# A change to a kernel

A Trainium2 kernel in raw Bass. Each change is traced through the code before it is run; then its result is given, and at the end why.

## The inputs

The reference program's inputs, by name, type and shape:

~~~text
x: float32 [16, 256, 128]
ctx_1024: float32 [16, 1601, 128]
L0_attn_Wq: float32 [128, 128]
L0_attn_bq: float32 [128]
L0_attn_Wk: float32 [128, 128]
L0_attn_bk: float32 [128]
L0_attn_Wv: float32 [128, 128]
L0_attn_bv: float32 [128]
L0_attn_Wo: float32 [128, 128]
L0_attn_bo: float32 [128]
L0_xattn_prefix_k: float32 [10, 128]
L0_xattn_prefix_v: float32 [10, 128]
L0_ffn_wg: float32 [64, 128]
L0_ffn_shared_w1: float32 [768, 128]
L0_ffn_shared_w2: float32 [128, 384]
L0_ffn_expert_w1: float32 [64, 768, 128]
L0_ffn_expert_w2: float32 [64, 128, 384]
~~~

## The kernel

This version passes the check below. Parts that the changes do not touch are left out, as marked.

~~~python
from contextlib import ExitStack
import numpy as np
import concourse.bass as bass
from concourse import mybir
F32 = mybir.dt.float32
BF16 = mybir.dt.bfloat16
I32 = mybir.dt.int32
ALU = mybir.AluOpType
ACT = mybir.ActivationFunctionType
AX = mybir.AxisListType
P = 128
BATCHES, SEQ, DIM = 16, 256, 128
TOKENS = BATCHES * SEQ
TILES = TOKENS // P
CTX, PREFIX = 1601, 10
KEYS = CTX + PREFIX
# ... lines 17 to 19 left out
EXPERTS, TOPK, CAP, FFN = 64, 8, 160, 384
FCH = FFN // P
SLOTS = EXPERTS * CAP
HALF = CAP // 2
SPARE = CAP
# ... lines 25 to 51 stand in the diff
def wait(eng, sem, value):
    if isinstance(value, int) and value <= 0:
        return
    eng.wait_ge(sem, value)
def wait_apart(eng, met, sem, value):
    if isinstance(value, int):
        return wait(eng, sem, value)
    value = eng.to_reg(value)
    eng.wait_ge(met, 1)
    eng.wait_ge(sem, value)
class Chain:
    def __init__(self, eng, sem, item, per):
        self.eng, self.sem, self.base, self.per, self.n = eng, sem, item * per, per, 0
    def __call__(self, instruction, met=None):
        instruction.then_inc(self.sem, 1)
        self.n += 1
        self.need(self.n, met)
    def mark(self, instruction):
        instruction.then_inc(self.sem, 1)
        self.n += 1
        return self.n
    def need(self, n, met=None):
        if met is not None:
            wait_apart(self.eng, met, self.sem, self.base + n)
        else:
            self.eng.wait_ge(self.sem, self.base + n)
    def end(self):
        assert self.n == self.per, (self.n, self.per)
def decoder_layer(nc, x, ctxT, ctxN, preT, preV, wqkvo, bcol, bo, wgT, sw, ew, cst, out):
# ... lines 81 to 83 left out
    with es:
        def sb(name, shape, dt=F32):
            return es.enter_context(nc.sbuf_tensor(name, shape, dt))
        def sem(name):
            return es.enter_context(nc.semaphore(name))
        X = sb("X", [P, TILES, DIM])
        x3T = sb("x3T", [P, TOKENS])
        C = sb("C", [P, C_END])
        ident = C[:, C_ID:C_ID + P]
        W = sb("W", [P, 6, DIM])
        bias = sb("bias", [P, 5])
# ... lines 95 to 127 stand in the diff
        q2T = sb("q2T", [P, 2, P])
        mx = sb("mx", [P, 2, 4])
# ... lines 130 to 136 left out
        vv3 = sb("vv3", [P, 2])
        vh3 = sb("vh3", [P, 2])
# ... lines 139 to 144 stand in the diff
        gsum = sb("gsum", [P, 2])
        top = sb("top", [P, 2, TOPK])
        left = sb("left", [P, 2, EXPERTS])
        tsum = sb("tsum", [P, 2])
        mask = sb("mask", [P, 2, EXPERTS], BF16)
        before = sb("before", [P, 2, EXPERTS], BF16)
# ... lines 151 to 161 left out
        er = sb("er", [HALF, STEP, 2, ROW])
        tok4 = sb("tok4", [HALF, STEP, 2])
        gate4 = sb("gate4", [HALF, STEP, 2])
        xeT = sb("xeT", [P, 2, CAP])
        sil4 = sb("sil4", [P, 2, FCH * CAP])
        g4 = sb("g4", [P, 2, FCH * CAP])
# ... lines 168 to 176 stand in the diff
        a_x = sem("a_x")
        a_stats = sem("a_stats")
        a_rstd = sem("a_rstd")
# ... lines 180 to 201 stand in the diff
        a_norm2 = sem("a_norm2")
        k_in = [sem("k_in0"), sem("k_in1")]
# ... lines 204 to 228 left out
        b_scat = [sem(f"b_scat{i}") for i in range(STEP)]
# ... lines 230 to 238 left out
        r_in = [sem(f"r_in{i}") for i in range(STEP)]
        e_xTp = sem("e_xTp")
        e_xT = sem("e_xT")
# ... lines 242 to 251 left out
        def tile_of(t):
            return X[:, bass.ds(t, 1), :].rearrange("p a c -> p (a c)")
# ... lines 254 to 269 stand in the diff
            def load_ctx(b, p, after):
                if after:
                    sp.wait_ge(b_sc, 4 * (b - 1))
                sp.dma_start(KT[:, p, 0:CTX], ctxT[b]).then_inc(k_in[p], 16)
                if after:
                    sp.wait_ge(b_pv, 2 * (b - 1))
# ... lines 276 to 303 left out
            ov = out[0:TOKENS, :].rearrange("(n p) c -> p n c", p=P)
            with sp.Fori(0, TOKENS // BANK // 2) as k:
                for p in range(2):
# ... lines 307 to 313 stand in the diff
                for i in range(STEP):
                    load_expert(k * STEP + i, i, True)
                    sp.wait_ge(e_xTp, (k - 1) * STEP + i + 1)
                    sp.wait_ge(e_row, (k - 1) * STEP + i + 1)
                    load_rows(k * STEP + i, i)
        @block.gpsimd
        def _(pool):
            last_slot, last_row = pool.to_reg(SLOTS - 1), pool.to_reg(TOKENS + SPARE - 1)
            pool.memset(ones[:, :], 1.0)
            pool.memset(mhalf[:, :], -0.5).then_inc(a_norm2, 1)
            pool.memset(before[:, :, :], 0.0).then_inc(s_poolc, 1)
            pool.memset(blank[:, :, :], 0.0).then_inc(s_poolc, 1)
            pool.wait_ge(s_poolc, 2)
# ... lines 327 to 357 stand in the diff
                    pool.indirect_dma_start(slots, bass.IndirectOffsetOnAxis(ap=idx[:, r, k:k + 1], axis=0),
                                            rows[:, r, :], None, bounds_check=last_slot, oob_is_err=False)\
                        .then_inc(b_scat[r], 16)
            def period(t, r, k, lo, hi):
# ... lines 362 to 368 stand in the diff
                wait_apart(pool, s_blank, e_y, e + 1)
                for h in range(2):
# ... lines 371 to 382 left out
            for p in range(2):
                pool.wait_ge(e_add[p], 32 * (EXPERTS // 2))
            pool.dma_start(out[0:TOKENS, :].rearrange("(p r) c -> p (r c)", p=P),
                           acc1[0:TOKENS, :].rearrange("(p r) c -> p (r c)", p=P),
                           accum_op=ALU.add, max_dma_last_dim=4096).then_inc(f_add, 16)
# ... lines 388 to 456 stand in the diff
                if lo <= 0 <= hi:
                    wait(pe, b_q2T, t + 1)
# ... lines 459 to 461 left out
                    for i in range(4):
                        c0, c1 = i * BANK, min(KEYS, (i + 1) * BANK)
                        last = mm(ps[:, i, 0:c1 - c0], q2T[:, p, :], KT[:, batch, c0:c1], start=True, stop=True)
                        if i % 2:
                            last.then_inc(b_sc, 1)
                def transposed(gr):
# ... lines 468 to 474 left out
                    for n in range(4 * gr, min(KCH, 4 * gr + 4)):
                        w = P if n < KCH - 1 else KLAST
                        last = tr(ps[0:w, 4 + gr % 2, (n % 4) * P:(n % 4 + 1) * P], pe2[:, o, n * P:n * P + w], ident)
# ... lines 478 to 508 left out
                if lo <= 2 <= hi:
                    wait(pe, b_x3n, t - 1)
                    wait(pe, b_rkd, t - 2)
                    tr(ps[:, 7, 0:P], rows[:, (r + 2) % STEP, 0:DIM], ident).then_inc(b_x3Tp, 1)
                if lo <= 1 <= hi:
                    wait(pe, b_pTd, 2 * t)
                    values(8, KCH).then_inc(b_pv, 1)
# ... lines 516 to 526 stand in the diff
                        pe.wait_ge(d_g, 3 * c - FCH + j + 1)
                    for bank, f, s in ((3 + j, FFN + j * P, d_gate), (j, j * P, d_up)):
                        mm(ps[:, bank, :], SW[:, f:f + P], x3T[:, bass.ds(c * BANK, BANK)],
                           start=True, stop=True).then_inc(s, 1)
            def down3(c, p):
# ... lines 532 to 534 left out
                for i in range(4):
                    for j in range(FCH):
                        last = mm(ps[:, 6 + p, i * P:(i + 1) * P], g3[:, p, j, i * P:(i + 1) * P],
                                  SW[:, 2 * FFN + j * DIM:2 * FFN + (j + 1) * DIM],
                                  start=(j == 0), stop=(j == FCH - 1))
                last.then_inc(d_y, 1)
            pe.wait_ge(b_x3T, TILES)
            pe.wait_ge(b_lexp, TILES)
            pe.wait_ge(b_rkd, TILES)
# ... lines 544 to 553 stand in the diff
                if lo <= 0 <= hi:
                    pe.wait_ge(e_xT, e + 1)
# ... lines 556 to 558 left out
                    for f0, bank in ((FFN, 3), (0, 1)):
                        for j in range(FCH):
# ... lines 561 to 566 stand in the diff
                        pe.wait_ge(e_yT, e - 1)
                    w = EWT[:, (i - 1) % STEP, 2 * FFN:]
                    for j in range(FCH):
                        last = mm(ps[:, 5, 0:CAP], w[:, j * DIM:(j + 1) * DIM], g4[:, 1 - p, j * CAP:(j + 1) * CAP],
                                  start=(j == 0), stop=(j == FCH - 1))
                    last.then_inc(e_yTp, 1)
                if lo <= 2 <= hi:
                    pe.wait_ge(e_yT, e - 1)
                    if not (isinstance(e, int) and e < 3):
                        pe.wait_ge(e_y, e - 2)
# ... lines 577 to 626 stand in the diff
                                   scale=rs2[:, bass.ds(t + 1, 1)]).then_inc(b_q2n, 1)
                if lo <= 1 <= hi:
                    for gr, s in ((0, b_pTa), (1, b_pTb)):
                        wait(act, b_pTp, 4 * (t - 1) + gr + 1)
                        wait(act, b_pv, t - 2)
                        act.activation(pT[:, o, gr * BANK:(gr + 1) * BANK], ps[:, 4 + gr, :], ACT.Copy).then_inc(s, 1)
                if lo <= 0 <= hi:
                    wait(act, b_max, t + 1)
                    wait(act, b_pTp, 4 * (t - 1))
                    act.activation(pe2[:, p, :], ps[:, 0:4, :].rearrange("p a b -> p (a b)")[:, 0:KEYS], ACT.Exp,
                                   bias=nmx[:, p:p + 1], accum_out=sm2[:, r:r + 1]).then_inc(b_exp, 1)
                if lo <= -1 <= hi:
                    wait(act, b_q2Tp, t + 2)
                    act.activation(q2T[:, o, :], ps[:, 4, 0:P], ACT.Copy).then_inc(b_q2T, 1)
                if lo <= 2 <= hi:
# ... lines 642 to 649 stand in the diff
                    if not (isinstance(c, int) and c == 0):
                        act.wait_ge(d_g, 3 * c - FCH + j + 1)
# ... lines 652 to 655 left out
            def step(e, i, k, lo, hi):
                p = i % 2
# ... lines 658 to 752 stand in the diff
                x3, rt, sl, mc = Chain(dve, c_x3, t - 2, 12), Chain(dve, c_rt, t - 3, 5), \
                    Chain(dve, c_sl, t - 3, 2), Chain(dve, c_mx, t, 2)
                row2, row3 = (r + 2) % STEP, (r + 1) % STEP
# ... lines 756 to 815 left out
                if third:
                    rt.need(n_sum)
                    dve.reciprocal(tsum[:, o:o + 1], tsum[:, o:o + 1]).then_inc(b_wsum, 1)
# ... lines 819 to 825 stand in the diff
                    wait(dve, b_wsum, t - 2)
                    dve.tensor_scalar(rows[:, row3, DIM:DIM + EXPERTS], gt[:, o, :], tsum[:, o:o + 1], None, ALU.mult)
# ... lines 828 to 859 left out
                if last:
                    wait(dve, b_pTp, 4 * (t - 1) + 4)
                    dve.tensor_copy(pT[0:KLAST, o, 3 * BANK:3 * BANK + P], ps[0:KLAST, 5, 0:P]).then_inc(b_pTd, 1)
# ... lines 863 to 869 stand in the diff
                    dve.wait_ge(d_up, 3 * c + j + 1)
                    if not (isinstance(c, int) and c < 2):
                        dve.wait_ge(d_y, c - 1)
                    dve.tensor_tensor(g3[:, p, j, :], sil3[:, j, :], ps[:, j, :], ALU.mult).then_inc(d_g, 1)
# ... lines 874 to 882 left out
            def two3(k):
                for p in range(2):
                    mul3(2 * k + p, p)
                    c = 2 * k + p - 1
                    dve.wait_ge(d_y, c + 1)
                    wait(dve, d_st[1 - p], 16 * (k - 1 + p))
                    dve.tensor_tensor(o3[:, 1 - p, :, :].rearrange("p a c -> p (a c)"), ps[:, 7 - p, :],
                                      X[:, bass.ds(4 * c, 4), :].rearrange("p a c -> p (a c)"), ALU.add)\
                        .then_inc(d_o, 1)
# ... lines 892 to 895 left out
            def step(e, i, k, lo, hi):
                p = i % 2
                if lo <= 0 <= hi:
                    dve.wait_ge(e_sil, e + 1)
                    dve.wait_ge(e_h, 2 * e + 2)
                    if not (isinstance(e, int) and e < 2):
                        dve.wait_ge(e_yTp, e - 1)
                    dve.tensor_tensor(g4[:, p, :], sil4[:, p, :], ps[:, 1 + p, 0:FCH * CAP], ALU.mult).then_inc(e_g, 1)
                if lo <= 2 <= hi:
                    i2 = (i + 2) % STEP
                    dve.wait_ge(e_yp, e - 1)
                    dve.wait_ge(e_row, e - 1)
                    gate = gate4[:, i2, :].unsqueeze(2).to_broadcast([HALF, 2, DIM])
                    dve.tensor_tensor(yr[:, i2, :, :], ps[0:HALF, 6, 0:2 * DIM].rearrange("p (h c) -> p h c", h=2),
                                      gate, ALU.mult).then_inc(e_y, 1)
                if lo <= 0 <= hi:
                    if not (isinstance(e, int) and e < STEP):
                        dve.wait_ge(e_add[p], 32 * (2 * k + i // 2 - 1))
                    dve.wait_ge(r_in[i], 16 * (k + 1))
# ... lines 915 to 939 stand in the diff
    import concourse.bacc as bacc
# ... lines 941 to 948 left out
        return lay(np.concatenate([a, b], axis=-1))
# ... lines 950 to 952 left out
    bq, bk, bv, bo = (np.asarray(w) for w in (L0_attn_bq, L0_attn_bk, L0_attn_bv, L0_attn_bo))
# ... lines 954 to 973 left out
~~~

## The check

Each version is built for the chip and then run in the instruction-level simulator with its race detector on. The run must end, and the outputs must be finite and agree with the reference within bounds. A version can fail by a data race, a semaphore race, a deadlock, NaN or inf, wrong values, a read of memory that it has not written, or a refusal by the build. The simulator fills memory that was never written with NaN and refuses most reads of bytes that still belong to an earlier tile. The race detector takes semaphore waits and drains, with what follows from them, as order. Queue order serves between TensorE's matmuls and transposes, except in the row-tile case below; on another engine it does not order a compute instruction's write after an earlier compute instruction's read, whatever the distance. It also counts as data races, when nothing orders them, two engines on one PSUM bank and 32-partition quadrant, reads included; two matmuls from different row tiles of one tiling mode into one bank and quadrant; and two Pool instructions in which different Q7 cores both read or both write the same 16 partitions, the cores being counted from each operand's start partition. A wait on an engine's compute instruction covers its earlier compute instructions. Most reads of SBUF or PSUM bytes last written under another tensor's name are refused, padding included.

## Change 1, to the kernel above

~~~diff
--- before.py
+++ after.py
@@ -25,27 +25,26 @@
 ZROWS = 76
 ROW = DIM + EXPERTS + 1
 EPS = 1e-5
-GROUP = 4
 STEP = 4
 BANK = 512
 CHOSEN = 16384
 FLOAT_EPS = float(np.finfo(np.float32).eps)
 FAR = 1.0e6
 EW = 2 * FFN + FCH * DIM
-C_ID, C_COS, C_SIN, C_MASK = 0, 128, 384, 640
-C_TRI, C_BASE, C_END = 1024, 1152, 1216
+C_ID, C_MASK, C_TRI, C_BASE = 0, P, 2 * P, 3 * P
+C_COS = C_BASE + EXPERTS
+C_SIN = C_COS + 2 * SEQ
+C_END = C_SIN + 2 * SEQ
 def constants():
     c = np.zeros((P, C_END), np.float32)
     c[:, C_ID:C_ID + P] = np.eye(P)
     inv = (1.0 / np.float32(10000.0) ** (np.arange(0, DIM, 2, dtype=np.float32) / np.float32(DIM))).astype(np.float32)
     ang = np.repeat(np.arange(SEQ, dtype=np.float32)[:, None] * inv[None, :], 2, axis=-1)
     sign = np.where(np.arange(DIM) % 2 == 0, -1.0, 1.0).astype(np.float32)
-    c[:, C_COS:C_COS + SEQ] = np.cos(ang).T
-    c[:, C_SIN:C_SIN + SEQ] = np.sin(ang).T * sign[:, None]
-    q = np.arange(P)[:, None]
-    far = np.float32(-1e30)
-    c[:, C_MASK:C_MASK + P] = np.where(np.arange(P)[None] <= q, 0, far)
-    c[:, C_MASK + 2 * P:C_MASK + 3 * P] = c[:, C_MASK:C_MASK + P]
+    for w, scale in enumerate((np.float32(DIM) ** -0.5, 1.0)):
+        c[:, C_COS + w * SEQ:C_COS + (w + 1) * SEQ] = np.cos(ang).T * scale
+        c[:, C_SIN + w * SEQ:C_SIN + (w + 1) * SEQ] = np.sin(ang).T * sign[:, None] * scale
+    c[:, C_MASK:C_MASK + P] = np.where(np.arange(P)[None] <= np.arange(P)[:, None], 0, np.float32(-1e30))
     c[:, C_TRI:C_TRI + P] = np.arange(P)[:, None] < np.arange(P)[None]
     c[:, C_BASE:C_BASE + EXPERTS] = np.arange(EXPERTS) * CAP + 1
     return c
@@ -95,33 +94,35 @@
         bo_all = sb("bo_all", [P, DIM])
         WG = sb("WG", [P, EXPERTS])
         SW = sb("SW", [P, EW])
-        mhalf = sb("mhalf", [P, 2 * GROUP])
+        mhalf = sb("mhalf", [P, 2 * STEP])
         tri = sb("tri", [P, P], BF16)
         ones = sb("ones", [P, P], BF16)
-        turn = sb("turn", [P, 1], BF16)
         chosen = sb("chosen", [P, P], BF16)
-        st1 = sb("st1", [P, 2 * GROUP, 6])
-        mv1 = sb("mv1", [P, 2 * GROUP, 2])
-        rs1 = sb("rs1", [P, 2 * GROUP])
-        vv1 = sb("vv1", [P, 2 * GROUP])
-        xn = sb("xn", [P, 2 * GROUP, DIM])
-        xnT = sb("xnT", [P, GROUP, SEQ])
+        maskb = sb("maskb", [P, P], BF16)
+        identb = sb("identb", [P, P], BF16)
+        st1 = sb("st1", [P, 4, 6])
+        mv1 = sb("mv1", [P, 4, 2])
+        rs1 = sb("rs1", [P, 4])
+        vv1 = sb("vv1", [P, 4])
+        bv_all = sb("bv_all", [P, P])
+        xn = sb("xn", [P, 4, DIM])
+        xnT = sb("xnT", [P, 2, SEQ])
         rc = sb("rc", [P, 2, 2 * SEQ])
         rsn = sb("rsn", [P, 2, 2 * SEQ])
-        qk = sb("qk", [P, GROUP, 2 * SEQ])
-        v1 = sb("v1", [P, GROUP, SEQ])
-        pr = sb("pr", [P, GROUP, 3 * P])
-        nm1 = sb("nm1", [P, GROUP, 2])
-        sm1 = sb("sm1", [P, GROUP, 2])
-        ri1 = sb("ri1", [P, GROUP, 2])
-        prT = sb("prT", [P, GROUP, 3 * P])
-        oT = sb("oT", [P, GROUP, SEQ])
+        qk = sb("qk", [P, 2, 2 * SEQ])
+        v1 = sb("v1", [P, STEP, SEQ])
+        pr = sb("pr", [P, 2, 3 * P])
+        nm1 = sb("nm1", [P, 2, 2])
+        sm1 = sb("sm1", [P, STEP, 2])
+        ri1 = sb("ri1", [P, STEP, 2])
+        prT = sb("prT", [P, 2, 3 * P])
+        oT = sb("oT", [P, 2, SEQ])
         KT = sb("KT", [P, 2, KEYS])
         V = sb("V", [P, 2, KCH, DIM])
-        st2 = sb("st2", [P, 2 * GROUP, 6])
-        mv2 = sb("mv2", [P, 2 * GROUP, 2])
-        vv2 = sb("vv2", [P, 2 * GROUP])
-        ms2 = sb("ms2", [P, 2 * GROUP])
+        st2 = sb("st2", [P, 2 * STEP, 6])
+        mv2 = sb("mv2", [P, 2 * STEP, 2])
+        vv2 = sb("vv2", [P, 2 * STEP])
+        ms2 = sb("ms2", [P, 2 * STEP])
         rs2 = sb("rs2", [P, TILES])
         nm2 = sb("nm2", [P, TILES])
         q2n = sb("q2n", [P, 2, DIM])
@@ -139,6 +140,7 @@
         ra3 = sb("ra3", [P, 2])
         rs3 = sb("rs3", [P, 2])
         rows = sb("rows", [P, STEP, ROW])
+        tok0 = sb("tok0", [P, STEP])
         x3s = sb("x3s", [P, 2, P])
         nlm = sb("nlm", [P, 2])
         gt = sb("gt", [P, 2, EXPERTS])
@@ -168,9 +170,14 @@
         yT = sb("yT", [P, 2, CAP])
         yr = sb("yr", [HALF, STEP, 2, DIM])
         ps = es.enter_context(nc.psum_tensor("ps", [P, 8, BANK], F32))
-        s_const = sem("s_const")
+        s_x0 = sem("s_x0")
+        s_x1 = sem("s_x1")
+        s_attn = sem("s_attn")
+        s_ffn = sem("s_ffn")
+        s_bvw = sem("s_bvw")
         s_kvfix = sem("s_kvfix")
         s_blank = sem("s_blank")
+        s_tok0 = sem("s_tok0")
         s_fill = sem("s_fill")
         s_ready = sem("s_ready")
         s_poolc = sem("s_poolc")
@@ -180,22 +187,22 @@
         a_xn = sem("a_xn")
         a_xnTp = sem("a_xnTp")
         a_xnT = sem("a_xnT")
-        a_qkv = sem("a_qkv")
+        a_qkp = sem("a_qkp")
+        a_vp = sem("a_vp")
         a_rope = sem("a_rope")
         a_qk = sem("a_qk")
         a_v = sem("a_v")
         a_sc = sem("a_sc")
         a_max = sem("a_max")
         a_exp = sem("a_exp")
-        a_prob = sem("a_prob")
+        a_ri = sem("a_ri")
         a_prTp = sem("a_prTp")
         a_prT = sem("a_prT")
         a_oTp = sem("a_oTp")
         a_oT = sem("a_oT")
         a_outp = sem("a_outp")
         a_x1 = sem("a_x1")
-        a_c1, a_c2, a_c3, a_c4 = sem("a_c1"), sem("a_c2"), sem("a_c3"), sem("a_c4")
-        a_turn = sem("a_turn")
+        a_c1, a_c2 = sem("a_c1"), sem("a_c2")
         a_stats2 = sem("a_stats2")
         a_neg2 = sem("a_neg2")
         a_rstd2 = sem("a_rstd2")
@@ -254,16 +261,16 @@
         block = es.enter_context(nc.Block())
         @block.sync
         def _(sp):
-            half = TILES // 2
             xt = x.rearrange("(n p) c -> p n c", p=P)
-            sp.dma_start(X[:, 0:8, :], xt[:, 0:8, :]).then_inc(s_const, 16)
-            sp.dma_start(C[:, :], cst).then_inc(s_const, 16)
-            sp.dma_start(W[:, :, :], wqkvo).then_inc(s_const, 16)
-            sp.dma_start(bias[:, :], bcol).then_inc(s_const, 16)
-            sp.dma_start(bo_all[:, :], bo.to_broadcast([P, DIM])).then_inc(s_const, 16)
-            sp.dma_start(X[:, 8:TILES, :], xt[:, 8:TILES, :]).then_inc(s_const, 16)
-            sp.dma_start(WG[:, :], wgT).then_inc(s_const, 16)
-            sp.dma_start(SW[:, :], sw).then_inc(s_const, 16)
+            first = 2 * STEP
+            sp.dma_start(X[:, 0:first, :], xt[:, 0:first, :]).then_inc(s_x0, 16)
+            sp.dma_start(C[:, :], cst).then_inc(s_attn, 16)
+            sp.dma_start(W[:, :, :], wqkvo).then_inc(s_attn, 16)
+            sp.dma_start(bias[:, :], bcol).then_inc(s_attn, 16)
+            sp.dma_start(bo_all[:, :], bo.to_broadcast([P, DIM])).then_inc(s_attn, 16)
+            sp.dma_start(X[:, first:TILES, :], xt[:, first:TILES, :]).then_inc(s_x1, 16)
+            sp.dma_start(WG[:, :], wgT).then_inc(s_ffn, 16)
+            sp.dma_start(SW[:, :], sw).then_inc(s_ffn, 16)
             for p in range(2):
                 sp.dma_start(KT[:, p, CTX:KEYS], preT).then_inc(s_kvfix, 16)
                 sp.dma_start(V[CLAST:KLAST, p, KCH - 1, :], preV).then_inc(s_kvfix, 16)
@@ -307,7 +314,7 @@
                     sp.wait_ge(d_o, 2 * k + p + 1)
                     sp.dma_start(ov[:, bass.ds(8 * k + 4 * p, 4), :], o3[:, p, :, :]).then_inc(d_st[p], 16)
             for i in range(STEP):
-                sp.wait_ge(b_scat[i], 16 * TOPK * TILES // STEP)
+                sp.wait_ge(b_scat[i], 16 * (TOPK * TILES // STEP + 1))
             for i in range(STEP):
                 load_rows(i, i)
             with sp.Fori(1, EXPERTS // STEP) as k:
@@ -327,31 +334,37 @@
             pool.iota(blank[:, :, ROW - 1:ROW].bitcast(I32), pattern=[[HALF, 2], [0, 1]], base=TOKENS,
                       channel_multiplier=1).then_inc(s_blank, 1)
             for i in range(STEP):
-                pool.iota(rows[:, i, ROW - 1:ROW].bitcast(I32), pattern=[[0, 1]], base=P * (i - STEP),
-                          channel_multiplier=1).then_inc(s_poolc, 1)
-            pool.wait_ge(s_const, 8 * 16)
-            with pool.Fori(0, BATCHES // GROUP) as g:
-                for j in range(GROUP):
-                    b = g * GROUP + j
-                    pool.wait_ge(a_stats, b + 1)
-                    pool.tensor_tensor(rs1[:, 2 * j:2 * j + 2], vv1[:, 2 * j:2 * j + 2], mhalf[:, 0:2], ALU.pow)\
-                        .then_inc(a_rstd, 1)
-                for j in range(GROUP):
-                    b = g * GROUP + j
-                    pool.wait_ge(a_xn, b + 1)
-                    xb = X[:, bass.ds(2 * b, 2), :]
+                pool.iota(tok0[:, i:i + 1].bitcast(I32), pattern=[[0, 1]], base=P * (i - STEP),
+                          channel_multiplier=1).then_inc(s_tok0, 1)
+            pool.wait_ge(s_tok0, STEP)
+            for i in range(STEP):
+                pool.dma_start(rows[:, i, ROW - 1:ROW], tok0[:, i:i + 1]).then_inc(b_scat[i], 16)
+            def period(b, r, k, lo, hi):
+                if lo <= -2:
+                    n = 2 * (r % 2)
+                    pool.wait_ge(a_stats, b + 3)
+                    pool.tensor_tensor(rs1[:, n:n + 2], vv1[:, n:n + 2], mhalf[:, 0:2], ALU.pow).then_inc(a_rstd, 1)
+                if lo <= -1 <= hi:
+                    if isinstance(b, int) and b == -1:
+                        pool.wait_ge(s_bvw, 3)
+                    pool.wait_ge(a_xn, b + 2)
+                    xb = X[:, bass.ds(2 * (b + 1), 2), :]
                     pool.tensor_tensor(xb, xb, bo_all[:, :].unsqueeze(1).to_broadcast([P, 2, DIM]), ALU.add)\
                         .then_inc(a_x, 1)
-                    pool.wait_ge(a_rope, b + 1)
-                    pool.tensor_tensor(qk[:, j, :], rc[:, j % 2, :], rsn[:, j % 2, :], ALU.add).then_inc(a_qk, 1)
-                wait_apart(pool, s_blank, a_stats2, GROUP * (g + 1))
-                pool.tensor_scalar(ms2[:, :], mv2[:, :, 0], -1.0, None, ALU.mult).then_inc(a_neg2, 1)
-                rs = rs2[:, bass.ds(2 * GROUP * g, 2 * GROUP)]
-                pool.tensor_tensor(rs, vv2[:, :], mhalf[:, :], ALU.pow).then_inc(a_rstd2, 1)
-                pool.wait_ge(a_neg2, g + 1)
-                pool.wait_ge(a_rstd2, g + 1)
-                pool.tensor_tensor(nm2[:, bass.ds(2 * GROUP * g, 2 * GROUP)], ms2[:, :], rs, ALU.mult)\
-                    .then_inc(a_norm2, 1)
+                if lo <= 0 <= hi:
+                    pool.wait_ge(a_rope, 2 * b + 2)
+                    wait(pool, a_sc, b - 1)
+                    pool.tensor_tensor(qk[:, r % 2, :], rc[:, r % 2, :], rsn[:, r % 2, :], ALU.add).then_inc(a_qk, 1)
+                if r == STEP - 1 and lo <= 4 <= hi:
+                    wait_apart(pool, s_blank, a_stats2, b - 3)
+                    pool.tensor_scalar(ms2[:, :], mv2[:, :, 0], -1.0, None, ALU.mult).then_inc(a_neg2, 1)
+                    rs = rs2[:, bass.ds(2 * (b - 7), 2 * STEP)]
+                    pool.tensor_tensor(rs, vv2[:, :], mhalf[:, :], ALU.pow).then_inc(a_rstd2, 1)
+                    pool.wait_ge(a_neg2, k)
+                    pool.wait_ge(a_rstd2, k)
+                    pool.tensor_tensor(nm2[:, bass.ds(2 * (b - 7), 2 * STEP)], ms2[:, :], rs, ALU.mult)\
+                        .then_inc(a_norm2, 1)
+            periods(pool, period, BATCHES, 2, 4)
             def scatter(t, r, ks):
                 wait_apart(pool, s_blank, b_idx, t + 1)
                 for k in ks:
@@ -362,7 +375,7 @@
                 if lo <= 3 <= hi:
                     scatter(t - 3, (r + 1) % STEP, range(TOPK))
             pool.wait_ge(s_fill, 64)
-            periods(pool, period)
+            periods(pool, period, TILES, 1, 3)
             def add(e, i, k):
                 if not (isinstance(e, int) and e < 2):
                     pool.wait_ge(e_add[i % 2], 32 * (2 * k + i // 2))
@@ -388,69 +401,67 @@
             pool.wait_ge(f_add, 16)
         @block.tensor
         def _(pe):
-            pe.wait_ge(s_const, 8 * 16)
+            pe.wait_ge(s_attn, 4 * 16)
             mm, tr = pe.matmul, pe.transpose
-            with pe.Fori(0, BATCHES // GROUP) as g:
-                for j in range(GROUP):
-                    b = g * GROUP + j
-                    pe.wait_ge(a_xn, b + 1)
-                    if j < 2:
-                        if j == 0:
-                            pe.wait_ge(a_turn, g + 1)
-                    else:
-                        pe.wait_ge(a_xnT, b - 1)
-                    tr(ps[:, j % 2, 0:P], xn[:, 2 * j, :], ident)
-                    tr(ps[:, j % 2, P:2 * P], xn[:, 2 * j + 1, :], ident).then_inc(a_xnTp, 1)
-                for j in range(GROUP):
-                    b = g * GROUP + j
+            pe.wait_ge(s_bvw, 1)
+            mm(ps[:, 6, 0:DIM], bv_all[:, :], W[:, 5, :], start=True, stop=True).then_inc(s_bvw, 1)
+            pe.wait_ge(s_ready, 1)
+            def period(b, r, k, lo, hi):
+                p, o = r % 2, 1 - r % 2
+                if isinstance(b, int) and b == 0:
+                    pe.wait_ge(s_bvw, 3)
+                if lo <= 0 <= hi:
                     pe.wait_ge(a_xnT, b + 1)
-                    if j >= 2:
-                        pe.wait_ge(a_rope, b - 1)
-                        pe.wait_ge(a_v, b - 1)
-                    for w, (bank, col) in enumerate([(2, 0), (4, 0), (2, SEQ), (4, SEQ)]):
-                        mm(ps[:, bank + j % 2, col:col + SEQ], W[:, w, :], xnT[:, j, :], start=True, stop=True)
+                    wait(pe, a_rope, 2 * b)
+                    for w in range(2):
+                        for i in range(2):
+                            last = mm(ps[:, w, i * SEQ:(i + 1) * SEQ], W[:, 2 * w + i, :], xnT[:, p, :],
+                                      start=True, stop=True)
+                        last.then_inc(a_qkp, 1)
+                    wait(pe, a_v, b)
                     for i in range(2):
-                        last = mm(ps[:, 6 + j % 2, i * P:(i + 1) * P], xnT[:, j, i * P:(i + 1) * P], W[:, 4, :],
+                        last = mm(ps[:, 2, i * P:(i + 1) * P], xnT[:, p, i * P:(i + 1) * P], W[:, 4, :],
                                   start=True, stop=True)
-                    last.then_inc(a_qkv, 1)
-                for j in range(GROUP):
-                    b = g * GROUP + j
-                    pe.wait_ge(a_qk, b + 1)
-                    if j == 0:
-                        pe.wait_ge(a_rope, b + GROUP)
-                    if j >= 2:
-                        pe.wait_ge(a_max, b - 1)
-                    mm(ps[:, 2 + j % 2, 0:P], qk[:, j, 0:P], qk[:, j, SEQ:SEQ + P], start=True, stop=True)
-                    mm(ps[:, 2 + j % 2, P:3 * P], qk[:, j, P:2 * P], qk[:, j, SEQ:2 * SEQ], start=True,
-                       stop=True).then_inc(a_sc, 1)
-                for j in range(GROUP):
-                    b = g * GROUP + j
-                    pe.wait_ge(a_prob, b + 1)
-                    if j >= 2:
-                        pe.wait_ge(a_prT, b - 1)
+                    last.then_inc(a_vp, 1)
+                if lo <= -1 <= hi:
+                    pe.wait_ge(a_xn, b + 2)
+                    wait(pe, a_xnT, b + 1)
+                    for i in range(2):
+                        last = tr(ps[:, 7, i * P:(i + 1) * P], xn[:, 2 * o + i, :], ident)
+                    last.then_inc(a_xnTp, 1)
+                if lo <= 1 <= hi:
+                    pe.wait_ge(a_qk, b)
+                    wait(pe, a_exp, b - 1)
+                    for q0, c0, width in ((0, 0, P), (P, P, SEQ)):
+                        mm(ps[:, 3, c0:c0 + width], qk[:, o, q0:q0 + P], qk[:, o, SEQ:SEQ + width],
+                           start=True, stop=False)
+                        last = mm(ps[:, 3, c0 + q0:c0 + q0 + P], identb[:, :], maskb[:, :], start=False, stop=True)
+                    last.then_inc(a_sc, 1)
+                if lo <= 2 <= hi:
+                    pe.wait_ge(a_exp, b - 1)
+                    wait(pe, a_prT, b - 2)
                     for i in range(3):
-                        last = tr(ps[:, 4 + j % 2, i * P:(i + 1) * P], pr[:, j, i * P:(i + 1) * P], ident)
+                        last = tr(ps[:, 4, i * P:(i + 1) * P], pr[:, p, i * P:(i + 1) * P], ident)
                     last.then_inc(a_prTp, 1)
-                for j in range(GROUP):
-                    b = g * GROUP + j
-                    pe.wait_ge(a_prT, b + 1)
-                    if j == 0:
-                        pe.wait_ge(a_v, b + GROUP)
-                    if j >= 2:
-                        pe.wait_ge(a_oT, b - 1)
-                    o = ps[:, 6 + j % 2, :]
-                    mm(o[:, 0:SEQ], v1[:, j, 0:P], prT[:, j, 0:SEQ], start=True, stop=False)
-                    mm(o[:, P:SEQ], v1[:, j, P:SEQ], prT[:, j, SEQ:3 * P], start=False, stop=True).then_inc(a_oTp, 1)
-                for j in range(GROUP):
-                    b = g * GROUP + j
-                    pe.wait_ge(a_oT, b + 1)
-                    if j >= 2:
-                        pe.wait_ge(a_x1, b - 1)
+                if lo <= 3 <= hi:
+                    pe.wait_ge(a_prT, b - 2)
+                    pe.wait_ge(a_v, b - 2)
+                    wait(pe, a_oT, b - 3)
+                    v = v1[:, (r + 1) % STEP, :]
+                    mm(ps[:, 5, 0:SEQ], v[:, 0:P], prT[:, o, 0:SEQ], start=True, stop=False)
+                    mm(ps[:, 5, P:SEQ], v[:, P:SEQ], prT[:, o, SEQ:3 * P], start=False, stop=True).then_inc(a_oTp, 1)
+                if lo <= 4 <= hi:
+                    pe.wait_ge(a_oT, b - 3)
+                    if isinstance(b, int):
+                        wait(pe, a_x1, b - 4)
                     for i in range(2):
-                        last = mm(ps[:, j % 2, i * P:(i + 1) * P], oT[:, j, i * P:(i + 1) * P], W[:, 5, :],
+                        last = mm(ps[:, 6, i * P:(i + 1) * P], oT[:, p, i * P:(i + 1) * P], W[:, 5, :],
                                   start=True, stop=True)
                     last.then_inc(a_outp, 1)
+            periods(pe, period, BATCHES, 2, 4)
             def period(t, r, k, lo, hi):
+                if isinstance(t, int) and t == 1:
+                    pe.wait_ge(a_x1, BATCHES)
                 p = r % 2
                 o = 1 - p
                 batch = (r // 2) % 2
@@ -516,11 +527,14 @@
                 if lo <= 2 <= hi:
                     wait(pe, b_x3T, t - 1)
                     mm(ps[:, 7, 0:EXPERTS], x3s[:, p, :], WG[:, :], start=True, stop=True).then_inc(b_lg, 1)
-            pe.wait_ge(a_x1, BATCHES)
+            for used in (a_v, a_exp, a_prT):
+                pe.wait_ge(used, BATCHES)
+            pe.wait_ge(a_rope, 2 * BATCHES)
             pe.wait_ge(s_kvfix, 64)
-            pe.wait_ge(s_ready, 1)
+            pe.wait_ge(s_ffn, 2 * 16)
             pe.wait_ge(s_poolc, 2)
-            periods(pe, period)
+            pe.wait_ge(s_ready, 2)
+            periods(pe, period, TILES, 1, 3)
             def up3(c, p):
                 for j in range(FCH):
                     if not (isinstance(c, int) and c == 0):
@@ -544,10 +558,13 @@
             up3(0, 0)
             up3(1, 1)
             down3(0, 0)
-            with pe.Fori(1, TOKENS // BANK // 2) as k:
+            def two3(k):
                 for p in range(2):
                     up3(2 * k + p, p)
                     down3(2 * k + p - 1, 1 - p)
+            two3(1)
+            with pe.Fori(2, TOKENS // BANK // 2) as k:
+                two3(k)
             down3(TOKENS // BANK - 1, 1)
             def step(e, i, k, lo, hi):
                 p = i % 2
@@ -561,6 +578,14 @@
                             last = mm(ps[:, bank + p, j * CAP:(j + 1) * CAP], EWT[:, i, f0 + j * P:f0 + (j + 1) * P],
                                       xeT[:, p, :], start=True, stop=True)
                         last.then_inc(e_h, 1)
+                if lo <= -1 <= hi:
+                    i1 = (i + 1) % STEP
+                    pe.wait_ge(r_in[i1], 16 * (k + 1 + (i + 1) // STEP))
+                    if not (isinstance(e, int) and e < 0):
+                        pe.wait_ge(e_xT, e + 1)
+                    for h in range(2):
+                        last = tr(ps[:, 0, h * HALF:(h + 1) * HALF], er[:, i1, h, 0:DIM], ident[0:HALF, 0:HALF])
+                    last.then_inc(e_xTp, 1)
                 if lo <= 1 <= hi:
                     pe.wait_ge(e_g, e)
                     if not (isinstance(e, int) and e < 2):
@@ -577,50 +602,39 @@
                     for h in range(2):
                         last = tr(ps[0:HALF, 6, h * P:(h + 1) * P], yT[:, p, h * HALF:(h + 1) * HALF], ident)
                     last.then_inc(e_yp, 1)
-                if lo <= -1 <= hi:
-                    i1 = (i + 1) % STEP
-                    pe.wait_ge(r_in[i1], 16 * (k + 1 + (i + 1) // STEP))
-                    if not (isinstance(e, int) and e < 0):
-                        pe.wait_ge(e_xT, e + 1)
-                    for h in range(2):
-                        last = tr(ps[:, 0, h * HALF:(h + 1) * HALF], er[:, i1, h, 0:DIM], ident[0:HALF, 0:HALF])
-                    last.then_inc(e_xTp, 1)
             pe.wait_ge(d_o, TOKENS // BANK)
-            steps(pe, step)
+            periods(pe, step, EXPERTS, 1, 2)
         @block.scalar
         def _(act):
-            act.wait_ge(s_const, 8 * 16)
-            with act.Fori(0, BATCHES // GROUP) as g:
-                for j in range(GROUP):
-                    b = g * GROUP + j
-                    act.wait_ge(a_xnTp, b + 1)
-                    act.activation(xnT[:, j, :], ps[:, j % 2, 0:SEQ], ACT.Copy).then_inc(a_xnT, 1)
-                for j in range(GROUP):
-                    b = g * GROUP + j
-                    act.wait_ge(a_qkv, b + 1)
-                    act.activation(v1[:, j, :], ps[:, 6 + j % 2, 0:SEQ], ACT.Copy).then_inc(a_v, 1)
-                for j in range(GROUP):
-                    b = g * GROUP + j
-                    act.wait_ge(a_max, b + 1)
+            def period(b, r, k, lo, hi):
+                p, o = r % 2, 1 - r % 2
+                if lo <= 0 <= hi:
+                    act.wait_ge(a_vp, b + 1)
+                    act.activation(v1[:, r, :], ps[:, 2, 0:SEQ], ACT.Copy).then_inc(a_v, 1)
+                if lo <= -1 <= hi:
+                    act.wait_ge(a_xnTp, b + 2)
+                    act.activation(xnT[:, o, :], ps[:, 7, 0:SEQ], ACT.Copy).then_inc(a_xnT, 1)
+                if lo <= 2 <= hi:
+                    act.wait_ge(a_prTp, b - 1)
+                    act.activation(prT[:, p, :], ps[:, 4, 0:3 * P], ACT.Copy).then_inc(a_prT, 1)
+                if lo <= 1 <= hi:
+                    act.wait_ge(a_max, b)
                     for i, (c0, c1) in enumerate(((0, P), (P, 3 * P))):
-                        last = act.activation(pr[:, j, c0:c1], pr[:, j, c0:c1], ACT.Exp, bias=nm1[:, j, i:i + 1],
-                                              accum_out=sm1[:, j, i:i + 1])
+                        last = act.activation(pr[:, o, c0:c1], ps[:, 3, c0:c1], ACT.Exp, bias=nm1[:, o, i:i + 1],
+                                              accum_out=sm1[:, (r - 1) % STEP, i:i + 1])
                     last.then_inc(a_exp, 1)
-                for j in range(GROUP):
-                    b = g * GROUP + j
-                    act.wait_ge(a_prTp, b + 1)
-                    act.activation(prT[:, j, :], ps[:, 4 + j % 2, 0:3 * P], ACT.Copy).then_inc(a_prT, 1)
-                for j in range(GROUP):
-                    b = g * GROUP + j
-                    act.wait_ge(a_oTp, b + 1)
-                    act.activation(oT[:, j, :], ps[:, 6 + j % 2, 0:SEQ], ACT.Identity, bias=bias[:, 4:5])\
-                        .then_inc(a_oT, 1)
+                if lo <= 3 <= hi:
+                    act.wait_ge(a_oTp, b - 2)
+                    act.activation(oT[:, o, :], ps[:, 5, 0:SEQ], ACT.Copy).then_inc(a_oT, 1)
+            periods(act, period, BATCHES, 2, 4)
             def period(t, r, k, lo, hi):
                 p, o = r % 2, 1 - r % 2
                 if lo <= 3 <= hi:
                     wait(act, b_lmax, t - 2)
                     act.activation(gt[:, o, :], ps[:, 7, 0:EXPERTS], ACT.Exp, bias=nlm[:, o:o + 1],
                                    accum_out=gsum[:, o:o + 1]).then_inc(b_lexp, 1)
+                if isinstance(t, int) and t in (-1, STEP - 1):
+                    act.wait_ge(a_norm2, 2 if t < 0 else BATCHES // STEP + 1)
                 if lo <= -1 <= hi:
                     wait(act, b_q2Tp, t)
                     act.activation(q2n[:, o, :], tile_of(t + 1), ACT.Identity, bias=nm2[:, bass.ds(t + 1, 1)],
@@ -642,8 +656,7 @@
                     wait(act, b_x3Tp, t - 1)
                     act.activation(x3s[:, p, :], ps[:, 7, 0:P], ACT.Copy)
                     act.activation(x3T[:, bass.ds((t - 2) * P, P)], ps[:, 7, 0:P], ACT.Copy).then_inc(b_x3T, 1)
-            act.wait_ge(a_norm2, BATCHES // GROUP + 1)
-            periods(act, period)
+            periods(act, period, TILES, 1, 3)
             def silu3(c):
                 for j in range(FCH):
                     act.wait_ge(d_gate, 3 * c + j + 1)
@@ -658,95 +671,99 @@
                 if lo <= 0 <= hi:
                     act.wait_ge(e_h, 2 * e + 1)
                     act.activation(sil4[:, p, :], ps[:, 3 + p, 0:FCH * CAP], ACT.Silu).then_inc(e_sil, 1)
+                if lo <= -1 <= hi:
+                    act.wait_ge(e_xTp, e + 2)
+                    act.activation(xeT[:, 1 - p, :], ps[:, 0, 0:CAP], ACT.Copy).then_inc(e_xT, 1)
                 if lo <= 1 <= hi:
                     act.wait_ge(e_yTp, e)
                     if not (isinstance(e, int) and e < 3):
                         act.wait_ge(e_yp, e - 2)
                     act.activation(yT[:, 1 - p, :], ps[:, 5, 0:CAP], ACT.Copy).then_inc(e_yT, 1)
-                if lo <= -1 <= hi:
-                    act.wait_ge(e_xTp, e + 2)
-                    act.activation(xeT[:, 1 - p, :], ps[:, 0, 0:CAP], ACT.Copy).then_inc(e_xT, 1)
-            steps(act, step)
+            periods(act, step, EXPERTS, 1, 2)
         @block.vector
         def _(dve):
-            dve.wait_ge(s_const, 8 * 16)
-            dve.tensor_copy(tri[:, :], C[:, C_TRI:C_TRI + P])
-            dve.tensor_scalar(chosen[:, :], ident, float(CHOSEN), None, ALU.mult).then_inc(s_ready, 1)
-            dve.wait_ge(s_poolc, 2 + STEP)
-            dve.tensor_copy(turn[:, :], ones[:, 0:1]).then_inc(a_turn, 1)
-            with dve.Fori(0, BATCHES // GROUP) as g:
-                for j in range(GROUP):
-                    b = g * GROUP + j
-                    ch = Chain(dve, a_c1, b, 2)
+            def period(b, r, k, lo, hi):
+                p, o = r % 2, 1 - r % 2
+                ln1, ln2 = Chain(dve, a_c1, b + 2, 2), Chain(dve, a_c2, b - 4, 2)
+                if isinstance(b, int) and b == 0:
+                    dve.tensor_copy(tri[:, :], C[:, C_TRI:C_TRI + P])
+                    dve.tensor_scalar(chosen[:, :], ident, float(CHOSEN), None, ALU.mult).then_inc(s_ready, 1)
+                if lo <= -1 <= hi:
+                    dve.wait_ge(a_rstd, b + 2)
+                    wait(dve, a_xnTp, b)
                     for i in range(2):
-                        last = dve.bn_stats(st1[:, 2 * j + i, :], tile_of(2 * b + i))
-                    ch(last, s_ready)
+                        n = 2 * o + i
+                        last = dve.tensor_scalar(xn[:, n, :], tile_of(2 * (b + 1) + i), mv1[:, n, 0:1],
+                                                 rs1[:, n:n + 1], ALU.subtract, ALU.mult)
+                    last.then_inc(a_xn, 1)
+                if lo <= -2:
+                    if isinstance(b, int) and b == STEP - 2:
+                        dve.wait_ge(s_x1, 16)
                     for i in range(2):
-                        last = dve.bn_aggr(mv1[:, 2 * j + i, :], st1[:, 2 * j + i, :])
-                    ch(last)
-                    ch.end()
-                    dve.tensor_scalar(vv1[:, 2 * j:2 * j + 2], mv1[:, 2 * j:2 * j + 2, 1], EPS, None, ALU.add)\
+                        last = dve.bn_stats(st1[:, 2 * p + i, :], tile_of(2 * (b + 2) + i))
+                    n_st1 = ln1.mark(last)
+                def rotated(w):
+                    cols = slice(w * SEQ, (w + 1) * SEQ)
+                    dve.wait_ge(a_qkp, 2 * b + w + 1)
+                    if w == 0:
+                        wait(dve, a_qk, b - 1)
+                    for i, (dst, tab) in enumerate(((rc, C_COS), (rsn, C_SIN))):
+                        last = dve.scalar_tensor_tensor(dst[:, p, cols], ps[:, w, i * SEQ:(i + 1) * SEQ],
+                                                        bias[:, 2 * w + i:2 * w + i + 1],
+                                                        C[:, tab + w * SEQ:tab + (w + 1) * SEQ], ALU.add, ALU.mult)
+                    last.then_inc(a_rope, 1)
+                if lo <= 0 <= hi:
+                    rotated(0)
+                if lo <= -2:
+                    ln1.need(n_st1, s_x0)
+                    for i in range(2):
+                        last = dve.bn_aggr(mv1[:, 2 * p + i, :], st1[:, 2 * p + i, :])
+                    n_mv1 = ln1.mark(last)
+                if lo <= 0 <= hi:
+                    rotated(1)
+                if lo <= -2:
+                    ln1.need(n_mv1)
+                    dve.tensor_scalar(vv1[:, 2 * p:2 * p + 2], mv1[:, 2 * p:2 * p + 2, 1], EPS, None, ALU.add)\
                         .then_inc(a_stats, 1)
-                for j in range(GROUP):
-                    b = g * GROUP + j
-                    dve.wait_ge(a_rstd, b + 1)
+                if isinstance(b, int) and b == -2:
+                    dve.wait_ge(s_attn, 4 * 16)
+                    dve.tensor_copy(bv_all[:, :], bias[:, 4:5].to_broadcast([P, P])).then_inc(s_bvw, 1)
+                    dve.tensor_copy(maskb[:, :], C[:, C_MASK:C_MASK + P])
+                    dve.tensor_copy(identb[:, :], ident).then_inc(s_ready, 1)
+                    dve.wait_ge(s_bvw, 2)
+                    dve.tensor_tensor(bo_all[:, :], bo_all[:, :], ps[:, 6, 0:DIM], ALU.add).then_inc(s_bvw, 1)
+                if lo <= 1 <= hi:
+                    dve.wait_ge(a_sc, b)
+                    wait(dve, a_exp, b - 2)
+                    dve.tensor_reduce(nm1[:, o, 0:1], ps[:, 3, 0:P], AX.X, ALU.max, negate=True)
+                    dve.tensor_reduce(nm1[:, o, 1:2], ps[:, 3, P:3 * P], AX.X, ALU.max, negate=True)\
+                        .then_inc(a_max, 1)
+                if lo <= 2 <= hi:
+                    dve.wait_ge(a_exp, b - 1)
+                    dve.reciprocal(ri1[:, (r + 2) % STEP, :], sm1[:, (r + 2) % STEP, :]).then_inc(a_ri, 1)
+                if lo <= 4 <= hi:
+                    if r == 0:
+                        dve.wait_ge(a_norm2, k)
+                    dve.wait_ge(a_outp, b - 3)
+                    dve.wait_ge(a_x, b - 3)
+                    dve.wait_ge(a_ri, b - 3)
                     for i in range(2):
-                        n = 2 * j + i
-                        last = dve.tensor_scalar(xn[:, n, :], tile_of(2 * b + i),
-                                                 mv1[:, n, 0:1], rs1[:, n:n + 1], ALU.subtract, ALU.mult)
-                    last.then_inc(a_xn, 1)
-                for j in range(GROUP):
-                    b = g * GROUP + j
-                    dve.wait_ge(a_qkv, b + 1)
-                    if j >= 2:
-                        dve.wait_ge(a_qk, b - 1)
-                    for w in range(2):
-                        cols = slice(w * SEQ, (w + 1) * SEQ)
-                        dve.scalar_tensor_tensor(rc[:, j % 2, cols], ps[:, 2 + j % 2, cols], bias[:, 2 * w:2 * w + 1],
-                                                 C[:, C_COS:C_COS + SEQ], ALU.add, ALU.mult)
-                        last = dve.scalar_tensor_tensor(rsn[:, j % 2, cols], ps[:, 4 + j % 2, cols],
-                                                        bias[:, 2 * w + 1:2 * w + 2], C[:, C_SIN:C_SIN + SEQ],
-                                                        ALU.add, ALU.mult)
-                    last.then_inc(a_rope, 1)
-                for j in range(GROUP):
-                    b = g * GROUP + j
-                    dve.wait_ge(a_sc, b + 1)
-                    ch = Chain(dve, a_c2, b, 1)
-                    ch(dve.scalar_tensor_tensor(pr[:, j, :], ps[:, 2 + j % 2, 0:3 * P], float(DIM) ** -0.5,
-                                                C[:, C_MASK:C_MASK + 3 * P], ALU.mult, ALU.add))
-                    ch.end()
-                    dve.tensor_reduce(nm1[:, j, 0:1], pr[:, j, 0:P], AX.X, ALU.max, negate=True)
-                    dve.tensor_reduce(nm1[:, j, 1:2], pr[:, j, P:3 * P], AX.X, ALU.max, negate=True).then_inc(a_max, 1)
-                for j in range(GROUP):
-                    b = g * GROUP + j
-                    dve.wait_ge(a_exp, b + 1)
-                    ch = Chain(dve, a_c3, b, 1)
-                    ch(dve.reciprocal(ri1[:, j, :], sm1[:, j, :]))
-                    ch.end()
-                    dve.tensor_scalar(pr[:, j, 0:P], pr[:, j, 0:P], ri1[:, j, 0:1], None, ALU.mult)
-                    dve.tensor_scalar(pr[:, j, P:3 * P], pr[:, j, P:3 * P], ri1[:, j, 1:2], None, ALU.mult)\
-                        .then_inc(a_prob, 1)
-                for j in range(GROUP):
-                    b = g * GROUP + j
-                    dve.wait_ge(a_outp, b + 1)
-                    dve.wait_ge(a_x, b + 1)
-                    xb = X[:, bass.ds(2 * b, 2), :].rearrange("p a c -> p (a c)")
-                    dve.tensor_tensor(xb, ps[:, j % 2, 0:SEQ], xb, ALU.add).then_inc(a_x1, 1)
-                    if j == 0:
-                        wait_apart(dve, s_ready, a_norm2, g + 1)
-                    wait_apart(dve, s_ready, a_x1, b + 1)
-                    ch = Chain(dve, a_c4, b, 4)
+                        xb = tile_of(2 * (b - 4) + i)
+                        last = dve.scalar_tensor_tensor(xb, ps[:, 6, i * P:(i + 1) * P], ri1[:, r, i:i + 1], xb,
+                                                        ALU.mult, ALU.add)
+                    last.then_inc(a_x1, 1)
+                    wait_apart(dve, s_x0, a_x1, b - 3)
                     for i in range(2):
-                        n = ch.mark(dve.bn_stats(st2[:, 2 * j + i, :], X[:, bass.ds(2 * b + i, 1), :]
-                                                 .rearrange("p a c -> p (a c)")))
+                        last = dve.bn_stats(st2[:, 2 * r + i, :], tile_of(2 * (b - 4) + i))
+                    ln2(last, s_x0)
                     for i in range(2):
-                        ch.need(n - 1 + i, s_ready)
-                        ch.mark(dve.bn_aggr(mv2[:, 2 * j + i, :], st2[:, 2 * j + i, :]))
-                    ch.need(4)
-                    ch.end()
-                    dve.tensor_scalar(vv2[:, 2 * j:2 * j + 2], mv2[:, 2 * j:2 * j + 2, 1], EPS, None, ALU.add)\
+                        last = dve.bn_aggr(mv2[:, 2 * r + i, :], st2[:, 2 * r + i, :])
+                    ln2(last)
+                    dve.tensor_scalar(vv2[:, 2 * r:2 * r + 2], mv2[:, 2 * r:2 * r + 2, 1], EPS, None, ALU.add)\
                         .then_inc(a_stats2, 1)
-                dve.tensor_copy(turn[:, :], ones[:, 0:1]).then_inc(a_turn, 1)
+            dve.wait_ge(s_x0, 16)
+            dve.wait_ge(s_poolc, 2)
+            periods(dve, period, BATCHES, 2, 4)
             def period(t, r, k, lo, hi):
                 p, o = r % 2, 1 - r % 2
                 now, last, prev, third = lo <= 0 <= hi, lo <= 1 <= hi, lo <= 2 <= hi, lo <= 3 <= hi
@@ -819,7 +836,7 @@
                 if prev:
                     x3.need(x3.n)
                     newton_a()
-                    wait(dve, b_scat[row2], 16 * TOPK * (k if r >= 2 else k - 1))
+                    wait(dve, b_scat[row2], 16 * (TOPK * (k if r >= 2 else k - 1) + 1))
                     tok = rows[:, row2, ROW - 1:ROW].bitcast(I32)
                     dve.tensor_scalar(tok, tok, float(STEP * P), None, ALU.add)
                 if third:
@@ -863,7 +880,7 @@
                 if third:
                     sl.need(n_slot)
                     dve.tensor_scalar(idx[:, row3, :], slot8[:, :], -1.0 - CHOSEN, None, ALU.add).then_inc(b_idx, 1)
-            periods(dve, period)
+            periods(dve, period, TILES, 1, 3)
             def mul3(c, p):
                 for j in range(FCH):
                     dve.wait_ge(d_sil, 3 * c + j + 1)
@@ -915,25 +932,17 @@
                     dve.tensor_copy(tok4[:, i, :], er[:, i, :, ROW - 1])
                     dve.tensor_copy(gate4[:, i, :], er[:, i, :, bass.ds(e + DIM, 1)].rearrange("p h a -> p (h a)"))\
                         .then_inc(e_row, 1)
-            steps(dve, step)
-def periods(eng, period):
-    period(-1, STEP - 1, -1, -1, -1)
-    for t in range(STEP):
-        period(t, t, 0, -1, t)
-    with eng.Fori(1, TILES // STEP - 1) as k:
+            periods(dve, step, EXPERTS, 1, 2)
+def periods(eng, period, items, ahead, behind):
+    def bounds(t):
+        return max(-ahead, t - items + 1), min(t, behind)
+    for t in range(-ahead, STEP):
+        period(t, t % STEP, t // STEP, *bounds(t))
+    with eng.Fori(1, items // STEP - 1) as k:
         for r in range(STEP):
-            period(k * STEP + r, r, k, -1, 4)
-    for t in range(TILES - STEP, TILES + 4):
-        period(t, t % STEP, t // STEP, -1 if t < TILES - 1 else t - TILES + 1, 4)
-def steps(eng, step):
-    step(-1, STEP - 1, -1, -1, -1)
-    for e in range(STEP):
-        step(e, e, 0, -1, e)
-    with eng.Fori(1, EXPERTS // STEP - 1) as k:
-        for i in range(STEP):
-            step(k * STEP + i, i, k, -1, 2)
-    for e in range(EXPERTS - STEP, EXPERTS + 2):
-        step(e, e % STEP, e // STEP, -1 if e < EXPERTS - 1 else e - EXPERTS + 1, 2)
+            period(k * STEP + r, r, k, -ahead, behind)
+    for t in range(items - STEP, items + behind):
+        period(t, t % STEP, t // STEP, *bounds(t))
 def kernel(x, ctx_1024, L0_attn_Wq, L0_attn_bq, L0_attn_Wk, L0_attn_bk, L0_attn_Wv, L0_attn_bv, L0_attn_Wo,
            L0_attn_bo, L0_xattn_prefix_k, L0_xattn_prefix_v, L0_ffn_wg, L0_ffn_shared_w1, L0_ffn_shared_w2,
            L0_ffn_expert_w1, L0_ffn_expert_w2):
~~~

### Trace

1. Hunks in order.
- Constants: GROUP goes. C is laid out ident 0, mask 128, tri 256, base 384, cos 448, sin 960, end 1472. The q half of each table carries DIM^-0.5.
- Buffers: maskb, identb, bv_all and tok0 are new, turn goes, and several buffers shrink to 2 or 4 slots.
- Semaphores: s_const splits into s_x0, s_x1, s_attn, s_ffn. s_bvw, s_tok0, a_qkp, a_vp, a_ri are new.
- SP: loads are split over the new semaphores, and the final b_scat count gains 16.
- Pool: the token column comes through tok0 and a DMA, and phase A becomes period(b).
- PE, ACT, DVE: phase A is skewed by -2..4. The mask is added by matmul, softmax division moves after Wo, and bv@Wo is folded into bo_all.
- PE: two3(1) is peeled. Expert transposes move earlier on PE and ACT.
- periods is generalised.

2. Helper. For 16, 2, 4 it runs t=-2..3, Fori 1..2 (4..11), then 12..19. Bounds at 13 are (-2,4), at 14 (-1,4), at 19 (4,4). Item 15 therefore enters at 13 and leaves at 19. For 32, 1, 3 the tail is 28..34. The dropped t=35 had lo 4, above every printed lag. For 64, 1, 2 the schedule equals the old one.

3. Space. C grows by 1 KiB, the bf16 pair and bv_all by another 1 KiB. qk, xnT, oT, pr and prT each lose two slots, so the total falls.

4. Start-up. DVE waits s_x0 16 and reads tiles 0..7 up to b=1; at b=2 (`b == STEP - 2`) it waits s_x1 before tile 8. At b=-2 it waits s_attn 64, copies bv_all (s_bvw 1), then maskb and identb (s_ready 1), and waits s_bvw 2. PE waits s_attn, s_bvw 1, issues the bank 6 matmul (2), then waits s_ready 1. DVE adds into bo_all (3). The three increments are strictly ordered. Pool waits 3 at b=-1 before reading bo_all, and PE waits 3 at b=0 before bank 6 returns. No cycle.

5. Arithmetic. bv_all.T @ Wo gives bv@Wo on every row, and normalised probabilities sum to one, so the fold is exact. identb.T @ maskb is the mask, placed at columns 0:128 and 256:384, the diagonal blocks. The second `start=True` clears bank 3's bits only after the first group is closed; its mask matmul then adds where bits are set. bf16 holds -1e30 as finite. Two bf16 operands into fp32 PSUM are legal.

6. DVE slots. Does bn_aggr for item b+2 overwrite mv1 while xn of item b still reads it? `rotated(0)` waits a_qkp 2b+1, PE reached that through a_xnT b+1, hence a_xn b+1. At b=0 that is a_qkp 1, which covers item 0. vv1 is covered by a_rstd b+2; st1 by the earlier chain wait. rs1 is rewritten by Pool after a_stats b+3, behind the same a_qkp wait.

7. Phase A buffers. xn: a_xnTp b. xnT: ACT waits a_vp b+1 before item b+1. rc: a_qk b-1. qk: a_sc b-1. nm1: a_exp b-2. pr: ACT waits a_prTp b-1 before exp of b-1; at b=3 that is 2, freeing slot 1 of item 1 and item 0's slot 0. prT, oT and v1 wait on PE period b, after PE's last read in period b-1. sm1: a_max b follows the reciprocal of item b-5. ri1 rewritten at b-2 over item b-6: period b-2 waited a_x1 b-5. Closed.

8. Banks. 0/1 a_rope 2b, 2 a_v b, 3 a_exp b-1 (after the DVE maxima), 4 a_prT b-2, 5 a_oT b-3, 7 a_xnT b+1. Bank 6 is the odd one: `if isinstance(b, int): wait(pe, a_x1, b - 4)` gives no wait in the loop. At b=5 PE writes item 1; DVE read item 0 in period 4. PE's `a_xn, b + 2` = 7 is met by DVE's first instruction group of period 5, after that read, and covers earlier DVE instructions. From 14 on, where a_xn stops partway, the integer wait holds.

9. Progress in a middle period. DVE b needs a_rstd b+2 (Pool b-1), then PE b's projection, which needs ACT b-1 and DVE b-1. PE's a_qk b comes from Pool b-1, whose needs are DVE b-1's stats and rope. PE lags 2..4 need ACT b-1. DVE lag 4 then needs a_outp b-3 from PE b. No loop. Starts: a_stats 1, a_rstd 1, a_xn 1, a_xnTp 1 follow in line.

10. Second norm. Pool acts at b=7, 11, 15, 19 with a_stats2 4, 8, 12, 16 and k=1..4. a_norm2 runs 1 (memset) to 5. DVE at b=8 waits 2 before reusing mv2; at b=16 it waits 4. `ms2` reuse at b=11 follows a_stats2 8, behind that DVE wait. X writes are waited by a_x1 b-3 before bn_stats; a_x b-3 orders Pool's add. The s_x0 apart wait has already been met at 16.

11. Phase B entry. ACT at t=-1 waits a_norm2 2, covering tiles 0..7, and reads 0..3 until t=3, where it waits 5. PE waits a_v, a_exp, a_prT 16 and a_rope 32; a_oT 16 and a_xnT 16 were met before. Bank 6 is guarded by a_x1 16 at t=1. The bank of `values` stands in left-out lines; its lag is 1, so t=1 is its first trip. SW and WG are behind s_ffn 32, tri and chosen behind s_ready 2.

12. Token column. Four iotas, s_tok0 4, then DMAs raise b_scat[i] to 16. DVE at t=2 waits 16 on row 0; at t=6 it waits 144 = 16*(8+1). SP ends at 1040 = 16*65, as issued. No scatter can increment before the first wait is met, since idx follows it. One doubt: tok0 holds -512..-1, bit patterns that read as NaN in F32, and the DMA names it F32. It is a same-dtype copy of written bytes, no arithmetic reads it as float, and DVE adds 512 through an I32 view before scattering. The copy is bit-preserving; whether a finiteness check looks at a plain copy is not shown.

13. Experts. PE puts e+1 into bank 0 after e_xT e+1. ACT writes xeT[1-p] after e_h 2e+1, which covers expert e-1's reads. r_in for e+1 depends on e-3 through e_xTp, e_row and, as load_expert stands before load_rows on SP, e_yTp. The move adds no cycle. two3(1) then Fori 2..3 covers chunks 2..7.

14. Forecast: every access traced has an order. The riskiest is the bank 6 write in the loop, closed by `pe.wait_ge(a_xn, b + 2)`. The remaining doubt is the NaN-patterned copy. A pass is expected.

Verdict before the run: it passes the check (chance of passing: 70 in 100).

### Result

The version produced NaN or inf.

~~~text
NonfiniteError: tok0 has 128 nan elements, 100%
~~~

## Trying a fix

Step 12 named the doubt that came true. The iotas leave -512..-1 in tok0, patterns that are NaN as F32, and `pool.dma_start(rows[:, i, ROW - 1:ROW], tok0[:, i:i + 1])` names both sides F32. One `[P, 1]` column is the message's 128 elements. The copy needs an integer dtype.

~~~diff
--- before.py
+++ after.py
@@ -141,5 +141,5 @@
         rs3 = sb("rs3", [P, 2])
         rows = sb("rows", [P, STEP, ROW])
-        tok0 = sb("tok0", [P, STEP])
+        tok0 = sb("tok0", [P, STEP], I32)
         x3s = sb("x3s", [P, 2, P])
         nlm = sb("nlm", [P, 2])
@@ -335,9 +335,9 @@
                       channel_multiplier=1).then_inc(s_blank, 1)
             for i in range(STEP):
-                pool.iota(tok0[:, i:i + 1].bitcast(I32), pattern=[[0, 1]], base=P * (i - STEP),
+                pool.iota(tok0[:, i:i + 1], pattern=[[0, 1]], base=P * (i - STEP),
                           channel_multiplier=1).then_inc(s_tok0, 1)
             pool.wait_ge(s_tok0, STEP)
             for i in range(STEP):
-                pool.dma_start(rows[:, i, ROW - 1:ROW], tok0[:, i:i + 1]).then_inc(b_scat[i], 16)
+                pool.dma_start(rows[:, i, ROW - 1:ROW].bitcast(I32), tok0[:, i:i + 1]).then_inc(b_scat[i], 16)
             def period(b, r, k, lo, hi):
                 if lo <= -2:
~~~

With tok0 declared I32 and the destination viewed as I32, the DMA moves the same four bytes per partition as integers, with no cast, and -512..-1 are ordinary values. DVE already adds 512 through an I32 view before a scatter reads the rows as F32. Sizes, counts and order stay as they were. The remaining risk is a fault later in the reworked phases that this early stop hid. Chance of passing: 77 in 100.

The patched version passed the check.

The run bears out the cause: declared as integers on both sides, the same copy passes, and no later fault shows. The patch quiets the check while the program does as before: the same four bytes per partition move on the same queue in the same order, so nothing is given up. It was not run on a chip. No run tested the `tok0` declaration and the destination view apart.

## Why change 1 failed

The deciding rule is that the F32 source of a plain copy is tested for finiteness, although nothing computes with it. It follows from the message and from a repair that changes only declared types.

Before the change the iota wrote the same values straight into `rows` under I32, and no printed F32 operand read them while they were negative.

The Trainium skill's DMA page calls the default operation a memcpy and ties casting to differing dtypes. Both sides were F32, so on a chip the bits should arrive intact.

The trace in hindsight. Step 12 failed in its judgement. It reached the fact, then set it aside because "no arithmetic reads it as float" and said that a check on a plain copy "is not shown". The printed code gave a contrast: the iota into `rows` and DVE's `tok` both used an I32 view, and the new `dma_start` was the first printed instruction to carry the negative numbers as F32. With "NaN or inf" among the ways a version fails, that should have ranked first in step 14, which put the bank 6 write ahead.

The tail of step 8 is loosely worded rather than false. The wait on `a_xn` still reaches 16 at b=14 and is absent only from 15, while the integer wait on `a_x1` already applies from b=12. The order it claims stands.

The counts of step 12, 144 at t=6 and 1040 at the end, hold, as does the 1 KiB of growth in `C` in step 3.

To carry over. When a change stages integers in a new buffer or moves them by DMA, work out their bit patterns under the dtype each operand declares. Negative small integers are NaN as F32, and this simulator refuses them even in a plain copy that a chip should carry unchanged.
